# A change to a kernel

A Trainium2 kernel in raw Bass. Each change is traced through the code before it is run; then its result is given, and at the end why.

## The inputs

The reference program's inputs, by name, type and shape:

~~~text
L0_attn_x: float32 [8, 512, 256]
L0_attn_w_qkv: float32 [256, 768]
L0_attn_w_out: float32 [256, 256]
L0_attn_decay_param: float32 [16]
L0_ffn_router_w: float32 [32, 256]
L0_ffn_router_b: float32 [32]
L0_ffn_gate_w: float32 [32, 192, 256]
L0_ffn_up_w: float32 [32, 192, 256]
L0_ffn_down_w: float32 [32, 256, 192]
L0_ffn_shared_gate_w: float32 [192, 256]
L0_ffn_shared_up_w: float32 [192, 256]
L0_ffn_shared_down_w: float32 [256, 192]
~~~

## The kernel

This version passes the check below. Parts that the changes do not touch are left out, as marked.

~~~python
import concourse.bass as bass
from concourse import mybir
from contextlib import ExitStack
def moe_block(nc, x, w_qkv, w_out, decay_param, router_w, router_b, w_early, w_late, out):
    f32, f16, i32, u32 = mybir.dt.float32, mybir.dt.float16, mybir.dt.int32, mybir.dt.uint32
    ALU = mybir.AluOpType
    ACT = mybir.ActivationFunctionType
    AX = mybir.AxisListType
    P = 128
    NB, S, H = x.shape
    T = NB * S
    NT = T // P
    TS = S // P
    HC = H // P
    HEADS = decay_param.shape[0]
    D = H // HEADS
    E = router_w.shape[0]
    I = (w_early.shape[2] - 3 * H + HC * P) // (2 * HC)
    K = 4
    LN_EPS = 1e-5
    DEN_EPS = 1e-6
    IC = I - P
    GU = 2 * I
    GUW = HC * 2 * GU
    DNW = 4 * H
    EW = GUW + DNW
    NE = E + 1
    PREP = 3
    EARLY = PREP * NB
    ROUTED = T * K // P + E - 1
    TILES = NT + ROUTED
    ROUND = 4
    DEEP = 16
    XG = 7
    BATCH = 8
    FEW = 4
    LISTED = (ROUTED + BATCH - 1) // BATCH * BATCH
    CAP = T + P
    ROW = 2 * H + 32
    ID_AT, SHARE_AT, EXP_AT = 2 * H, 2 * H + 8, 2 * H + 16
    SCALE = 1.8
    xv = x.rearrange("b (j p) h -> b p j h", p=P)
    ctx = ExitStack()
    with ctx:
        def sb(name, shape, dt):
            return ctx.enter_context(nc.sbuf_tensor(name, shape, dt))
        def ps(name, shape, dt=f32):
            return ctx.enter_context(nc.psum_tensor(name, shape, dt))
        def sem(name):
            return ctx.enter_context(nc.semaphore(name))
        ACCS = 3
        xrow = nc.dram_tensor("xrow_scratch", [T, ROW // 2], f32, kind="Internal").ap()
        xlist = nc.dram_tensor("xlist_scratch", [E * CAP, ROW // 2], f32, kind="Internal").ap()
        acc = [nc.dram_tensor(f"acc{n}_scratch", [T + P, H], f32, kind="Internal").ap() for n in range(ACCS)]
# ... lines 55 to 58 left out
        pad_block = nc.dram_tensor("pad_scratch", [P, ROW // 2], f32, kind="Internal").ap()
# ... lines 60 to 62 left out
        W = sb("W", [P, NE * EW], f16)
        LATE = (NE - EARLY) * EW // 2
        late = W[:, EARLY * EW:NE * EW].bitcast(f32)
        ARENA = 8448
        arena = sb("arena", [P, ARENA], f32)[:, :]
        def carver(region, size):
            at = [0]
            def carve(words):
                a = at[0]
                at[0] += words
                assert at[0] <= size, (at[0], size)
                return region[:, a:at[0]]
            return carve
# ... lines 76 to 78 left out
        wout_sb = carve(HC * H).rearrange("p (c n) -> p c n", c=HC)
        kv = [carve(S) for _ in range(HC)]
        kphi = [carve(S) for _ in range(HC)]
        qks = [carve(S) for _ in range(HC)]
        qphi = [carve(S) for _ in range(HC)]
        ksum = [carve(S) for _ in range(HC)]
        kvsum = [carve(S) for _ in range(HC)]
        attn_words = carve(HC * S)
        attnT = attn_words.rearrange("p (c t) -> p c t", c=HC)
        xn2 = attn_words.rearrange("p (j h) -> p j h", j=TS)
        rden_rows = attn_words.rearrange("p (j h) -> p j h", j=TS)
        xn = carve(TS * H).rearrange("p (j h) -> p j h", j=TS)
        head_sums = carve(P // D)
        minus16 = carve(P // 2).bitcast(f16)
        rden = carve(TS * HEADS)
        less = carve(TS)
        shift = carve(TS)
        wqkv_in = W[:, (EARLY - PREP) * EW:(EARLY - PREP) * EW + 2 * HC * 3 * H].bitcast(f32).rearrange("p (c n) -> p c n", c=HC)
        carve = carver(arena, ARENA)
        nat = carve(PREP * (3 * H + HC * (I + IC))).rearrange("p (e w) -> p e w", e=PREP)
        gu_nat = nat[:, :, 0:3 * H].rearrange("p e (m h) -> p e m h", m=3)
        dn_nat = nat[:, :, 3 * H:].rearrange("p e (c i) -> p e c i", c=HC)
        row_words = carve(TS * H).rearrange("p (j h) -> p j h", j=TS)
        rows = row_words.bitcast(f16)
        x_sb = [carve(TS * H).rearrange("p (j h) -> p j h", j=TS) for _ in range(2)]
        x1_sb = carve(TS * H).rearrange("p (j h) -> p j h", j=TS)
        xT2 = [carve(H).bitcast(f16).rearrange("p (s c t) -> p s c t", s=2, c=HC) for _ in range(2)]
        carve = carver(arena, ARENA)
        STAGES = 2
        PART_AT = [0, GU, 2 * GU, 2 * GU + 2 * H]
        PARTS = len(PART_AT) - 1
        stage = [[carve(PART_AT[p + 1] - PART_AT[p]) for p in range(PARTS)] for _ in range(STAGES)]
        owner_all = carve(LISTED)
        owner_i = carve(LISTED)[0:1].bitcast(i32)
        row_i = carve(LISTED)[0:1].bitcast(i32)
        counts, tiles, tile_end = carve(E), carve(E), carve(E)
        at_end, step_up = carve(E), carve(E)
        ended = [carve(E) for _ in range(2)]
        half_word = carve(I)
        matched, share, token = carve(DEEP * K), carve(DEEP), carve(DEEP).bitcast(i32)
        STAGED = PREP * (3 * H + HC * (I + IC))
        carve = carver(arena[:, STAGED:], ARENA - STAGED)
        y_sb = [carve(H) for _ in range(ROUND)]
        xg_words = [carve(ROW // 2) for _ in range(XG)]
        xg = [words.bitcast(f16) for words in xg_words]
        xT = [carve(H).bitcast(f16).rearrange("p (s c t) -> p s c t", s=2, c=HC) for _ in range(2)]
# ... lines 125 to 133 left out
        decay = sb("decay", [P, HC], f32)
# ... lines 135 to 143 left out
        before = sb("before", [P, P], f16)
# ... lines 145 to 157 left out
        LISTS = 4
# ... lines 159 to 183 left out
        psN = [psK, psQ]
        psO = psT[2][:, 3 * P // 2:]
        psA = [bank[:, 0:3 * P // 2].bitcast(f16) for bank in (psV, psT[2])]
        psY = [psD[:, 0, 0:H], psD[:, 1, 0:H]]
        consts_loaded = sem("consts_loaded")
        wqkv_loaded, wqkv_hi, wqkv_lo = sem("wqkv_loaded"), sem("wqkv_hi"), sem("wqkv_lo")
        wout_loaded, wout_scaled = sem("wout_loaded"), sem("wout_scaled")
        x_loaded = [sem(f"x_loaded{n}") for n in range(2)]
        residual_loaded = sem("residual_loaded")
        wstage_loaded = [sem(f"wstage_loaded{q}") for q in range(PREP)]
        minus_made = sem("minus_made")
        x1_stored = sem("x1_stored")
        xrow_stored = sem("xrow_stored")
        setup_pool = sem("setup_pool")
        consts_made = sem("consts_made")
        setup_mm = sem("setup_mm")
        setup_act = sem("setup_act")
        setup_dve = sem("setup_dve")
        ln_stats = [sem(f"ln_stats{n}") for n in range(2)]
        ln_aggr = [sem(f"ln_aggr{n}") for n in range(2)]
        ln_vare = [sem(f"ln_vare{n}") for n in range(2)]
        ln_rstd = [sem(f"ln_rstd{n}") for n in range(2)]
        ln_less, ln_shift = sem("ln_less"), sem("ln_shift")
        ln_words_made = sem("ln_words_made")
        xn_ready = sem("xn_ready")
        xn_transposed = sem("xn_transposed")
        xnT_hi, xn_less, xnT_ready = sem("xnT_hi"), sem("xn_less"), sem("xnT_ready")
        k_ready, q_ready, v_ready = sem("k_ready"), sem("q_ready"), sem("v_ready")
        k_acted, q_acted = sem("k_acted"), sem("q_acted")
        kphi_done, kv_done, ksum_done = sem("kphi_done"), sem("kv_done"), sem("ksum_done")
        qphi_done, kvsum_done = sem("qphi_done"), sem("kvsum_done")
        qks_done, qks_made, qkv_done = sem("qks_done"), sem("qks_made"), sem("qkv_done")
        den_ready = sem("den_ready")
        den_clipped, den_inverted = sem("den_clipped"), sem("den_inverted")
        rden_spread, rden_turned = sem("rden_spread"), sem("rden_turned")
        attn_done = sem("attn_done")
        proj_ready = sem("proj_ready")
# ... lines 221 to 258 left out
        def shared_tile(t):
            return 0 <= t < NT
        def routed_tile(t):
            return NT <= t < TILES
        def a_tile(t):
            return 0 <= t < TILES
        def listed(j):
            return rows_listed[j % LISTS], 16 * K * (j // LISTS + 1)
        LIST_FROM = [0, 0, 0] + [15 * n for n in range(NB - 2)] + [89]
        FETCHED = [(LIST_FROM[b] + 7) // K for b in range(NB + 2)]
        PADDED = [E * max(b - 1, 0) // (NB - 2) for b in range(NB + 1)]
        def y_sent(t):
            if shared_tile(t):
                return y_kept[t % ROUND], 16 * (t // ROUND + 1)
            return y_stored[t % ROUND], 16 * ((t - NT) // ROUND + 1)
        class Step:
            def __init__(self, b):
                self.b = b
                self.past, self.before, self.now, self.after = 2 <= b, 1 <= b <= NB, b < NB, b < NB - 1
        def steps(do):
            for b in range(NB + 1):
                do(Step(b))
        def wait_apart(eng, semaphore, value, place):
            eng.wait_ge(semaphore, value)
            nc.vector.memset(carrier[:, place:place + 1], 0.0)
        BANK_ORDER = [("xn2", 3, -2), ("prep", 7, -1), ("prep", 8, -1), ("prep", 0, 0), ("prep", 1, 0), ("prep", 2, 0), ("prep", 3, 0), ("prep", 4, 0),
                      ("rank", 0, -2), ("prep", 5, 0), ("prep", 6, 0), ("xn2", 0, -1), ("xn2", 1, -1), ("xn2", 2, -1)]
        BANK = {("prep", 0): 2, ("prep", 1): 0, ("prep", 2): 1, ("prep", 3): 2, ("prep", 4): 0, ("prep", 5): 1, ("rank", 0): 2,
                ("xn2", 0): 0, ("xn2", 1): 1, ("xn2", 2): 0, ("xn2", 3): 1, ("prep", 6): 2, ("prep", 7): 0, ("prep", 8): 1}
        def bank_of(kind, n):
            return psT[BANK[kind, n]]
        def rank_bank(b):
            return psV if b < NB - 2 else bank_of("rank", 0)
        def evacuated(kind, n, b):
            if kind == "rank":
                return picks_ranked, b + 1
            if kind == "prep":
                return prep_lo, 9 * b + n + 1
            return xT2_ready, TS * b + n + 1
        def uses_bank(kind, b):
            return (NB - 2 if kind == "rank" else 0) <= b < NB
        def wait_bank(eng, kind, n, b):
            at = [use[0:2] for use in BANK_ORDER].index((kind, n))
            at_step = b - BANK_ORDER[at][2]
            for step_no in range(at_step, at_step - 4, -1):
                for other, m, d in reversed(BANK_ORDER[:at] if step_no == at_step else BANK_ORDER):
                    if uses_bank(other, step_no + d) and BANK[other, m] == BANK[kind, n]:
                        eng.wait_ge(*evacuated(other, m, step_no + d))
                        return
        def load_expert(eng, b, q):
            eng.dma_start(nat[:, q], w_early[PREP * b + q]).then_inc(wstage_loaded[q], 16)
        def staged(b):
            return 16 * (b + 1)
        LATE_N = NE - EARLY
        IN_LAST_PASS = STAGES * PARTS
        def late_part(t):
            k = t - 2 - (t - 2) // 4
            return divmod(IN_LAST_PASS + k, PARTS) if 2 <= t and t % 4 != 1 and IN_LAST_PASS + k < PARTS * LATE_N else None
        WS = 256.0
        QKV_ORDER = (1, 0, 2)
        @block.sync
        def _(sp):
            row_at = [[sp.alloc_register(f"row_at{half}_{n}") for n in range(BATCH)] for half in range(2)]
            row_of = [0] * TILES
            def rows_of(batch):
                sp.load(row_at[batch % 2], row_i[0:1, BATCH * batch:BATCH * (batch + 1)])
                for n, r in enumerate(row_at[batch % 2][0:ROUTED - BATCH * batch]):
                    row_of[NT + BATCH * batch + n] = sp.snap(r, min_val=0, max_val=E * CAP - P)
            def load_late(n, p):
                if n >= STAGES:
                    sp.wait_ge(late_lo, PARTS * (n - STAGES) + p + 1)
                sp.dma_start(stage[n % STAGES][p], w_late[n][:, PART_AT[p]:PART_AT[p + 1]]).then_inc(late_loaded[n % STAGES][p], 16)
            def load_tile(t):
                c = t % XG
                if t >= XG:
                    sp.wait_ge(x_turned, t - XG + 1)
                    if routed_tile(t - XG):
                        sp.wait_ge(share_picked, t - XG - NT + 1)
                if shared_tile(t):
                    sp.dma_start(xg_words[c][:, 0:H], xrow_tiles[t][:, 0:H]).then_inc(xg_loaded[c], 16)
                else:
                    if t == NT:
                        for j in range(NT - LISTS, NT):
                            sp.wait_ge(*listed(j))
                        sp.wait_ge(pads_listed, 16 * E)
                    if (t - NT) % BATCH == 0:
                        rows_of((t - NT) // BATCH)
                    sp.dma_start(xg_words[c], xlist[bass.ds(row_of[t], P)]).then_inc(xg_loaded[c], 16)
            sp.dma_start(x_sb[0], xv[0]).then_inc(x_loaded[0], 16)
            sp.dma_start(wqkv_in, w_qkv.rearrange("(c p) n -> p c n", p=P)).then_inc(wqkv_loaded, 16)
            sp.dma_start(x_sb[1], xv[1]).then_inc(x_loaded[1], 16)
            for q in range(PREP):
                load_expert(sp, 0, q)
# ... lines 352 to 355 left out
            def store_payload(b):
                sp.wait_ge(ids_made, b + 1)
                sp.wait_ge(share_done, b + 1)
                sp.dma_start(xrow_v[b][:, :, H:ROW // 2], payload).then_inc(pay_stored, 16)
            FIRST = XG
            def load_list(j):
                if j >= LISTS:
                    sp.wait_ge(*listed(j - LISTS))
                if j == 0:
                    sp.wait_ge(pad_stored, 16)
                sp.wait_ge(xrow_stored, 16 * (j // TS + 1))
                sp.wait_ge(pay_stored, 16 * (j // TS + 1))
                sp.dma_start(list_row[j % LISTS][:, :], xrow_tiles[j]).then_inc(list_loaded[j % LISTS], 16)
            def step(st):
                b = st.b
                if b >= 3:
                    for j in range(FETCHED[b], FETCHED[b] + 2):
                        load_list(j)
                if 1 <= b < NB:
                    sp.wait_ge(prep_transposed, 9 * b)
                    load_expert(sp, b, 2)
                if st.after:
                    sp.wait_ge(prep_transposed, 9 * b + 3)
                    load_expert(sp, b + 1, 0)
                if b == NB:
                    sp.wait_ge(prep_transposed, 9 * NB)
                    for n in range(STAGES):
                        for p in range(PARTS):
                            load_late(n, p)
                    sp.wait_ge(xn_ready, TS * NB)
                    for t in range(FIRST):
                        load_tile(t)
                if st.before:
                    sp.wait_ge(x1_done, 2 * b)
                    sp.dma_start(x1_v[b - 1], x1_sb).then_inc(x1_stored, 16)
                if st.after:
                    sp.wait_ge(prep_transposed, 9 * b + 6)
                    load_expert(sp, b + 1, 1)
                if st.before:
                    sp.wait_ge(split_done, 2 * b)
                    sp.dma_start(xrow_v[b - 1][:, :, 0:H], row_words).then_inc(xrow_stored, 16)
                if st.now:
                    if not st.before:
                        sp.wait_ge(setup_mm, 1)
                    else:
                        sp.wait_ge(x1_stored, 16 * b)
                    sp.dma_start(x1_sb, xv[b]).then_inc(residual_loaded, 16)
                if st.past:
                    store_payload(b - 2)
# ... lines 405 to 418 left out
            AHEAD = XG - 1
# ... lines 420 to 444 left out
        def w_halves(e, part):
            off = 2 * part * GU if part < HC else GUW
            width = GU if part < HC else 2 * H
            return W[:, e * EW + off:e * EW + off + width], W[:, e * EW + off + width:e * EW + off + 2 * width], width
        @block.gpsimd
        def _(pool):
# ... lines 451 to 478 left out
            def kv_sum_product(b, c):
                if c == 0:
                    pool.wait_ge(qphi_done, HC * b + HC)
                pool.wait_ge(kvsum_done, HC * b + c + 1)
                nc.gpsimd.tensor_tensor(kvsum[c], qphi[c], kvsum[c], ALU.mult).then_inc(qkv_done, 1)
            def root(n, b):
                pool.wait_ge(ln_vare[n], b + 1)
                if n == 0 and b >= 1:
                    pool.wait_ge(xn_ready, TS * b)
                nc.gpsimd.tensor_tensor(rstd[n][:, :], vare[n][:, :], mhalf[:, :], ALU.pow).then_inc(ln_rstd[n], 1)
                if n == 0:
                    pool.wait_ge(ln_less, b + 1)
                    pool.wait_ge(ln_rstd[0], b + 1)
                    nc.gpsimd.tensor_tensor(shift, less, rstd[0][:, :], ALU.mult).then_inc(ln_shift, 1)
            def list_rows(a, z, paced=False):
                for n in range(a, z):
                    j = n // K
                    if paced:
                        pool.wait_ge(x_turned, (n - a) // 2 + 2)
                    if n % K == 0:
                        pool.wait_ge(list_loaded[j % LISTS], 16 * (j // LISTS + 1))
                        pool.wait_ge(dest_done, j // TS + 1)
                    nc.gpsimd.indirect_dma_start(xlist[:, :], bass.IndirectOffsetOnAxis(ap=dest[:, n:n + 1], axis=0),
                                                 list_row[j % LISTS][:, :], None).then_inc(rows_listed[j % LISTS], 16)
            def number_rows(b):
                if b >= 1:
                    pool.wait_ge(pay_stored, 16 * b)
                nc.gpsimd.iota(ids, [[P, TS], [0, 1]], base=P * TS * b, channel_multiplier=1).then_inc(ids_made, 1)
            def step(st):
                b = st.b
                def list_some(a, z):
                    if b >= 2:
                        list_rows(min(LIST_FROM[b] + a, LIST_FROM[b + 1]), min(LIST_FROM[b] + z, LIST_FROM[b + 1]))
# ... lines 512 to 536 left out
            for t in range(NT, TILES):
# ... lines 538 to 541 left out
                nc.gpsimd.indirect_dma_start(acc[t % ACCS][:, :], bass.IndirectOffsetOnAxis(ap=token[:, (t - NT) % DEEP:(t - NT) % DEEP + 1], axis=0),
                                             y_sb[t % ROUND], None, compute_op=ALU.add).then_inc(y_stored[t % ROUND], 16)
        @block.scalar
        def _(act):
# ... lines 546 to 549 left out
            def norm_in(b):
                act.wait_ge(ln_shift, b + 1)
                if b >= 1:
                    act.wait_ge(xn_transposed, HC * b)
                for j in range(TS):
                    nc.scalar.activation(xn[:, j], x_sb[b % 2][:, j], ACT.Identity, bias=shift[:, j:j + 1], scale=rstd[0][:, j:j + 1]).then_inc(xn_ready, 1)
            act.wait_ge(wqkv_loaded, 16)
            for which in QKV_ORDER:
                cols = slice(which * H, (which + 1) * H)
                nc.scalar.activation(wqkv[:, 0, :, cols], wqkv_in[:, :, cols], ACT.Copy, scale=WS).then_inc(wqkv_hi, 1)
            norm_in(0)
            act.wait_ge(setup_mm, 1)
            nc.scalar.activation(decay[:, :], psT[0][:, 0:HC], ACT.Exp, scale=-1.0).then_inc(setup_act, 1)
            nc.scalar.activation(head_sums, psT[1][:, 0:P].rearrange("p (h d) -> p h d", d=D)[:, :, 0], ACT.Copy).then_inc(setup_act, 1)
            nc.scalar.activation(rb[:, :], psV[:, 0:E], ACT.Copy).then_inc(setup_act, 1)
            nc.scalar.activation(rwT[:, :, 0, :], psD[:, 0, 0:HC * E].rearrange("p (c e) -> p c e", c=HC), ACT.Copy).then_inc(setup_act, 1)
            nc.scalar.activation(minus16, ident32[:, :], ACT.Copy, scale=-1 / WS).then_inc(minus_made, 1)
            act.wait_ge(wout_loaded, 16)
            nc.scalar.activation(wout_sb, wout_sb, ACT.Copy, scale=1 / (WS * WS)).then_inc(wout_scaled, 1)
            def act_tile(t):
                if t == 0:
# ... lines 571 to 576 left out
                if a_tile(t - 1):
                    u = (t - 1) % 2
                    act.wait_ge(a_turned, t)
                    nc.scalar.activation(aT[u].rearrange("p n t -> p (n t)"), psA[u], ACT.Copy).then_inc(aT_done, 1)
                if a_tile(t):
                    act.wait_ge(a_done, t + 1)
                    nc.scalar.activation(halves[t % 2][:, 0:I], act32[t % 2], ACT.Copy).then_inc(a_hi_done, 1)
                if a_tile(t - 2):
                    if t == 2:
# ... lines 586 to 589 left out
                    if routed_tile(t - 2):
                        act.wait_ge(share_picked, t - 2 - NT + 1)
                        nc.scalar.activation(y_sb[(t - 2) % ROUND], psY[t % 2], ACT.Copy, scale=share[:, (t - 2 - NT) % DEEP:(t - 2 - NT) % DEEP + 1]).then_inc(y_done, 1)
                    else:
                        nc.scalar.activation(y_sb[(t - 2) % ROUND], psY[t % 2], ACT.Copy, scale=1 / WS).then_inc(y_done, 1)
                if late_part(t):
                    if t == 2:
# ... lines 597 to 600 left out
            def late_high(n, p):
                act.wait_ge(late_loaded[n % STAGES][p], 16 * (n // STAGES + 1))
                hi, _, _ = w_halves(EARLY + n, p)
                nc.scalar.activation(hi, stage[n % STAGES][p], ACT.Copy, scale=WS).then_inc(late_hi, 1)
            def share_out(b):
                act.wait_ge(share_shifted, b + 1)
                nc.scalar.activation(shares, shares, ACT.Exp).then_inc(share_exp, 1)
            def xn_out_high(b):
                if b >= 1:
                    act.wait_ge(v_ready, HC * b)
                for c in range(HC):
                    act.wait_ge(xn_transposed, HC * b + c + 1)
                    nc.scalar.activation(xnT[:, 0, c, :], psN[c][:, :], ACT.Copy, scale=WS).then_inc(xnT_hi, 1)
            def xn_out_low(b, c):
                act.wait_ge(xn_less, HC * b + c + 1)
                nc.scalar.activation(xnT[:, 1, c, :], psN[c][:, :], ACT.Copy, scale=WS).then_inc(xnT_ready, 1)
            def rows_hi(b, h):
                act.wait_ge(xn2_ready, TS * b + 2 * h + 2)
                nc.scalar.activation(rows[:, 2 * h:2 * h + 2, 0:H], xn2[:, 2 * h:2 * h + 2], ACT.Copy).then_inc(hi_done, 1)
            def prep_high(b, n):
                act.wait_ge(prep_transposed, 9 * b + n + 1)
                dst, _, width = w_halves(PREP * b + n // 3, n % 3)
                nc.scalar.activation(dst, bank_of("prep", n)[:, 0:width], ACT.Copy, scale=WS).then_inc(prep_hi, 1)
            def prep_low(b, n):
                act.wait_ge(prep_less, 9 * b + n + 1)
                _, dst, width = w_halves(PREP * b + n // 3, n % 3)
                nc.scalar.activation(dst, bank_of("prep", n)[:, 0:width], ACT.Copy, scale=WS).then_inc(prep_lo, 1)
            def k_parts(b, c):
                act.wait_ge(k_ready, HC * b + c + 1)
                if b >= 1:
                    act.wait_ge(kvsum_done, HC * (b - 1) + c + 1)
                nc.scalar.activation(kv[c], psK[:, :], ACT.Exp, scale=1 / (WS * WS))
                nc.scalar.activation(kphi[c], psK[:, :], ACT.Relu, scale=1 / (WS * WS)).then_inc(k_acted, 1)
            def q_parts(b, c):
                act.wait_ge(q_ready, HC * b + c + 1)
                if b >= 1:
                    act.wait_ge(qkv_done, HC * (b - 1) + c + 1)
                nc.scalar.activation(qks[c], psQ[:, :], ACT.Exp, scale=1 / (WS * WS))
                nc.scalar.activation(qphi[c], psQ[:, :], ACT.Relu, scale=1 / (WS * WS)).then_inc(q_acted, 1)
            def spread_reciprocals(b):
                act.wait_ge(den_inverted, b + 1)
                if b >= 1:
                    act.wait_ge(split_done, 2 * b)
                nc.scalar.activation(attn_words.rearrange("p (n d) -> p n d", d=D), rden[:, :].unsqueeze(2).to_broadcast([P, TS * HEADS, D]), ACT.Copy).then_inc(rden_spread, 1)
            def xT2_out(b, j):
                act.wait_ge(xn2_transposed, TS * b + j + 1)
                if TS * b + j >= 2:
                    act.wait_ge(logits_ready, TS * b + j - 1)
                nc.scalar.activation(xT2[j % 2].rearrange("p s c t -> p (s c t)"),
                                     bank_of("xn2", j)[:, 0:H].bitcast(f16), ACT.Copy).then_inc(xT2_ready, 1)
            def step(st):
                b = st.b
                if st.now:
                    k_parts(b, 0)
                if st.before:
                    prep_low(b - 1, 6)
                    prep_high(b - 1, 7)
                    spread_reciprocals(b - 1)
                    prep_high(b - 1, 8)
                if st.now:
                    prep_high(b, 0)
                if st.before:
                    prep_low(b - 1, 7)
                    prep_low(b - 1, 8)
                if st.now:
                    prep_low(b, 0)
                    prep_high(b, 1)
                    prep_high(b, 2)
                if st.after:
                    norm_in(b + 1)
                if b + 2 < NB:
                    act.wait_ge(xn_ready, TS * (b + 1))
                    act.dma_start(x_sb[b % 2], xv[b + 2]).then_inc(x_loaded[b % 2], 16)
                if st.now:
                    prep_low(b, 1)
                    q_parts(b, 0)
                    prep_low(b, 2)
                    prep_high(b, 3)
                    k_parts(b, 1)
                    prep_high(b, 4)
                    prep_low(b, 3)
                    prep_high(b, 5)
                    q_parts(b, 1)
                if st.past:
                    share_out(b - 2)
                if b == NB:
                    for n in range(STAGES):
                        for p in range(PARTS):
                            late_high(n, p)
# ... lines 690 to 717 left out
        def _(dve):
            def norm_stats(n, src, b):
                for j in range(TS):
                    nc.vector.bn_stats(stats[n][:, j], src[:, j]).then_inc(ln_stats[n], 1)
                wait_apart(dve, ln_stats[n], TS * b + TS, n)
                for j in range(TS):
                    nc.vector.bn_aggr(mv[n][:, j], stats[n][:, j]).then_inc(ln_aggr[n], 1)
            def norm_vare(n, b):
                if n == 0 and b >= 1:
                    dve.wait_ge(ln_shift, b)
                wait_apart(dve, ln_aggr[n], TS * b + TS, 2 + n)
                nc.vector.tensor_tensor(vare[n][:, :], mv[n][:, :, 1], eps_words[:, :], ALU.add).then_inc(ln_vare[n], 1)
            def norm_less(b):
                if b >= 1:
                    dve.wait_ge(ln_shift, b)
                dve.wait_ge(ln_aggr[0], TS * b + TS)
                nc.vector.tensor_tensor(less, mv[0][:, :, 0], minus_words[:, :], ALU.mult).then_inc(ln_less, 1)
            nc.vector.memset(eps_words[:, :], LN_EPS).then_inc(ln_words_made, 1)
            nc.vector.memset(minus_words[:, :], -1.0).then_inc(ln_words_made, 1)
            dve.wait_ge(ln_words_made, 2)
            dve.wait_ge(x_loaded[0], 16)
            norm_stats(0, x_sb[0], 0)
            norm_vare(0, 0)
            norm_less(0)
            for n, which in enumerate(QKV_ORDER):
                cols = slice(which * H, (which + 1) * H)
                dve.wait_ge(wqkv_hi, n + 1)
                nc.vector.scalar_tensor_tensor(wqkv[:, 1, :, cols], wqkv_in[:, :, cols], WS, wqkv[:, 0, :, cols], ALU.mult, ALU.subtract).then_inc(wqkv_lo, 1)
            dve.wait_ge(setup_act, 4)
            nc.vector.tensor_scalar(decay[:, :], decay[:, :], 1.0, None, ALU.add).then_inc(setup_dve, 1)
            nc.vector.tensor_tensor(rwT[:, :, 1, :], psD[:, 0, 0:HC * E].rearrange("p (c e) -> p c e", c=HC),
                                    rwT[:, :, 0, :], ALU.subtract).then_inc(setup_dve, 1)
            dve.wait_ge(setup_dve, 2)
            nc.vector.memset(logits[:, :, :], 0.0).then_inc(logits_done, 1)
            nc.vector.reciprocal(decay[:, :], decay[:, :]).then_inc(setup_dve, 1)
            dve.wait_ge(setup_dve, 3)
            def norm(n, dst, src, b, done):
                dve.wait_ge(ln_rstd[n], b + 1)
                for j in range(TS):
                    nc.vector.tensor_scalar(dst[:, j], src[:, j], mv[n][:, j, 0:1], rstd[n][:, j:j + 1],
                                            ALU.subtract, ALU.mult).then_inc(done, 1)
            def add_logits(b):
                dve.wait_ge(logits_ready, TS * (b + 1))
                nc.vector.tensor_tensor(logits[:, :, :], psD[:, 1, 0:TS * E].rearrange("p (j e) -> p j e", e=E),
                                        rb[:, :].unsqueeze(1).to_broadcast([P, TS, E]), ALU.add).then_inc(logits_done, 1)
            def clip(b):
                dve.wait_ge(den_ready, b + 1)
                nc.vector.tensor_scalar(rden[:, :], psD[:, 0, 0:TS * HEADS], DEN_EPS, None, ALU.max).then_inc(den_clipped, 1)
            def invert(b):
                dve.wait_ge(den_clipped, b + 1)
                nc.vector.reciprocal(rden[:, :], rden[:, :]).then_inc(den_inverted, 1)
            def largest(b):
                wait_apart(dve, logits_done, b + 2, 4)
                for j in range(TS):
                    nc.vector.max(top8[:, j], logits[:, j]).then_inc(top_done, 1)
            def largest_at(b):
                wait_apart(dve, top_done, TS * (b + 1), 5)
                for j in range(TS):
                    nc.vector.max_index(idx8[:, j], top8[:, j], logits[:, j]).then_inc(topi_done, 1)
            def split_rows(b):
                for h in range(2):
                    part = slice(2 * h, 2 * h + 2)
                    dve.wait_ge(hi_done, 2 * b + h + 1)
                    dve.wait_ge(xn2_ready, TS * b + 2 * h + 2)
                    nc.vector.tensor_tensor(rows[:, part, H:2 * H], xn2[:, part], rows[:, part, 0:H], ALU.subtract).then_inc(split_done, 1)
            def phi_k(b, c):
                dve.wait_ge(k_acted, HC * b + c + 1)
                nc.vector.scalar_tensor_tensor(kphi[c], kv[c], 1.0, kphi[c], ALU.min, ALU.add).then_inc(kphi_done, 1)
            def phi_q(b, c):
                dve.wait_ge(q_acted, HC * b + c + 1)
                nc.vector.scalar_tensor_tensor(qphi[c], qks[c], 1.0, qphi[c], ALU.min, ALU.add).then_inc(qphi_done, 1)
            def k_sum(b, c):
                n = HC * b + c
                dve.wait_ge(kphi_done, n + 1)
                nc.vector.tensor_tensor_scan(ksum[c], decay[:, c:c + 1].to_broadcast([P, S]), kphi[c], 0.0, ALU.mult, ALU.add).then_inc(ksum_done, 1)
            def k_times_v(b, c):
                dve.wait_ge(v_ready, HC * b + c + 1)
                dve.wait_ge(kphi_done, HC * b + c + 1)
                if not (isinstance(b, int) and b == 0):
                    dve.wait_ge(attn_done, HC * b)
                nc.vector.tensor_tensor(kv[c], psV[:, :], kphi[c], ALU.mult).then_inc(kv_done, 1)
            def kv_sum(b, c):
                dve.wait_ge(kv_done, HC * b + c + 1)
                nc.vector.tensor_tensor_scan(kvsum[c], decay[:, c:c + 1].to_broadcast([P, S]), kv[c], 0.0, ALU.mult, ALU.add).then_inc(kvsum_done, 1)
            def attend(b, c):
                if c == 0:
                    dve.wait_ge(rden_turned, b + 1)
                    dve.wait_ge(qkv_done, HC * (b + 1))
                nc.vector.tensor_tensor(attnT[:, c, :], kvsum[c], psD[:, c, :], ALU.mult).then_inc(attn_done, 1)
            def add_residual(b, h):
                if h == 0:
                    dve.wait_ge(residual_loaded, 16 * (b + 1))
                dve.wait_ge(proj_ready, 2 * b + h + 1)
                nc.vector.tensor_tensor(x1_sb[:, 2 * h:2 * h + 2], psD[:, h, :].rearrange("p (j h) -> p j h", h=H),
                                        x1_sb[:, 2 * h:2 * h + 2], ALU.add).then_inc(x1_done, 1)
            def step(st):
                b = st.b
                if st.after:
                    dve.wait_ge(x_loaded[(b + 1) % 2], 16 * ((b + 1) // 2 + 1))
                    norm_stats(0, x_sb[(b + 1) % 2], b + 1)
                if st.past:
                    largest(b - 2)
# ... lines 820 to 846 left out
                if st.now:
                    phi_q(b, 0)
                    dve.wait_ge(ksum_done, HC * b + 1)
                    dve.wait_ge(qphi_done, HC * b + 1)
                    nc.vector.tensor_tensor(qks[0], qphi[0], ksum[0], ALU.mult).then_inc(qks_done, 1)
                if st.before:
                    norm_vare(1, b - 1)
# ... lines 854 to 869 left out
                if st.now:
                    phi_q(b, 1)
                    k_times_v(b, 1)
                    dve.wait_ge(ksum_done, HC * b + HC)
                    dve.wait_ge(qphi_done, HC * b + HC)
                    nc.vector.tensor_tensor(qks[1], qphi[1], ksum[1], ALU.mult).then_inc(qks_made, 1)
                    kv_sum(b, 0)
                    kv_sum(b, 1)
# ... lines 878 to 889 left out
            def link(instruction):
                links[0] += 1
                instruction.then_inc(chain, 1)
                dve.wait_ge(chain, links[0])
            def choose(b):
                v = nc.vector
                if b >= 1:
                    dve.wait_ge(pay_stored, 16 * b)
                v.tensor_tensor(shares, top8[:, :, 0:K], top8[:, :, 0:1].to_broadcast([P, TS, K]), ALU.subtract).then_inc(share_shifted, 1)
                dve.wait_ge(topi_done, TS * (b + 1))
                v.tensor_copy(row_experts, idx8[:, :, 0:K]).then_inc(exps_done, 1)
            def count_rows(b):
                v = nc.vector
                dve.wait_ge(exps_done, b + 1)
                v.tensor_tensor(picks_v, iota_e[:, :].unsqueeze(1).unsqueeze(1).to_broadcast([P, TS, K, E]),
                                row_experts.unsqueeze(3).to_broadcast([P, TS, K, E]), ALU.is_equal).then_inc(picks_made, 1)
                dve.wait_ge(picks_made, b + 1)
                link(v.tensor_tensor(paired, picks_v[:, :, 0:2], picks_v[:, :, 2:K], ALU.add))
                v.tensor_tensor(taken[:, :, :], paired[:, :, 0], paired[:, :, 1], ALU.add).then_inc(taken_done, 1)
                dve.wait_ge(taken_done, b + 1)
                v.tensor_tensor(seen[(b + 1) % 2][:, :, :], seen[b % 2][:, :, :], taken[:, :, :], ALU.add).then_inc(seen_done, 1)
            picks_v = picks[:, :].rearrange("p (j k e) -> p j k e", j=TS, k=K)
            ranked = picks[:, :].bitcast(mybir.dt.int16)
            ranked_v = ranked.rearrange("p (j k e) -> p j k e", j=TS, k=K)
            def rank_picks(b):
                v = nc.vector
                dve.wait_ge(rank_ready, b + 1)
                v.tensor_tensor(ranked_v, picks_v, rank_bank(b)[:, 0:TS * E].rearrange("p (j e) -> p j e", j=TS).unsqueeze(2).to_broadcast([P, TS, K, E]),
                                ALU.mult).then_inc(picks_ranked, 1)
                dve.wait_ge(picks_ranked, b + 1)
                v.tensor_reduce(rank[:, :], ranked.rearrange("p (n e) -> p n e", e=E), AX.X, ALU.add).then_inc(rank_done, 1)
            def place(b):
                v = nc.vector
                dve.wait_ge(rank_done, b + 1)
                v.scalar_tensor_tensor(dest[:, TS * K * b:TS * K * (b + 1)].rearrange("p (j k) -> p j k", k=K), row_experts, float(CAP), rank[:, :].rearrange("p (j k) -> p j k", k=K),
                                       ALU.mult, ALU.add).then_inc(dest_done, 1)
                dve.wait_ge(share_exp, b + 1)
                link(v.tensor_reduce(share_sum[:, :], shares, AX.X, ALU.add))
                link(v.reciprocal(share_sum[:, :], share_sum[:, :]))
                v.scalar_tensor_tensor(shares, shares, SCALE / WS, share_sum[:, :].unsqueeze(2).to_broadcast([P, TS, K]),
                                       ALU.mult, ALU.mult).then_inc(share_done, 1)
            def count_tiles():
                v = nc.vector
                dve.wait_ge(counts_ready, 1)
                v.tensor_copy(counts[:, :], psD[:, 0, 0:E]).then_inc(counts_kept, 1)
                dve.wait_ge(counts_kept, 1)
                link(v.tensor_scalar(tiles_i[:, :], counts[:, :], -1.0, None, ALU.add))
                link(v.tensor_scalar(tiles_i[:, :], tiles_i[:, :], P.bit_length() - 1, None, ALU.arith_shift_right))
            def end_tiles():
                v = nc.vector
                v.scalar_tensor_tensor(at_end[:, :], iota_e[:, :], float(CAP), counts[:, :], ALU.mult, ALU.add)
                link(v.tensor_copy(tiles[:, :], tiles_i[:, :]))
                link(v.tensor_tensor_scan(tile_end[:, :], one[:, :].to_broadcast([P, E]), tiles[:, :], 0.0, ALU.mult, ALU.add))
                link(v.scalar_tensor_tensor(at_end[:, :], tile_end[:, :], -float(P), at_end[:, :], ALU.mult, ALU.add))
                link(v.tensor_tensor(step_up[:, 0:E - 1], at_end[:, 1:E], at_end[:, 0:E - 1], ALU.subtract))
            def own_tiles(n):
                v = nc.vector
                link(v.tensor_scalar(ended[n][:, :], tile_end[:, :], row[:, n:n + 1], None, ALU.is_le, ALU.add, accum_out=owner[:, n:n + 1]))
                link(v.tensor_tensor(ended[n][:, 0:E - 1], ended[n][:, 0:E - 1], step_up[:, 0:E - 1], ALU.mult))
                link(v.tensor_reduce(first[:, n:n + 1], ended[n][:, 0:E - 1], AX.X, ALU.add))
            def place_tiles():
                v = nc.vector
                link(v.scalar_tensor_tensor(first[:, :], row[:, :], float(P), first[:, :], ALU.mult, ALU.add))
                link(v.tensor_scalar(first[:, :], first[:, :], at_end[:, 0:1], None, ALU.add))
                v.scalar_tensor_tensor(first_row[:, :], owner[:, :], float(E), first[:, :], ALU.is_lt, ALU.mult).then_inc(owner_done, 1)
            def tables_out():
                v = nc.vector
                dve.wait_ge(owner_turned, 1)
                link(v.tensor_copy(owner_all[:, :], psO[:, 0:LISTED]))
                v.tensor_scalar(owner_i[:, :], owner_all[0:1, :], float(E - 1), float(EW), ALU.min, ALU.mult).then_inc(tables_done, 1)
                v.tensor_copy(row_i[:, :], psO[0:1, LISTED:2 * LISTED]).then_inc(tables_done, 1)
            def turn_out(t):
                if t == 0:
                    dve.wait_ge(x1_stored, 16 * NB)
                dve.wait_ge(x_turned, t + 1)
                nc.vector.tensor_copy(xT[t % 2].rearrange("p s c t -> p (s c t)"), psX[t % 2]).then_inc(xT_done, 1)
            def share_pick(t):
                if routed_tile(t):
                    if t - NT >= DEEP:
                        dve.wait_ge(y_done, t - DEEP + 1)
                        dve.wait_ge(*y_sent(t - DEEP))
                    n = (t - NT) % DEEP
                    came = xg[t % XG]
                    nc.vector.tensor_copy(token[:, n:n + 1], came[:, ID_AT:ID_AT + 2].bitcast(i32)).then_inc(token_copied, 1)
                    nc.vector.scalar_tensor_tensor(matched[:, n * K:(n + 1) * K], came[:, EXP_AT:EXP_AT + 2 * K].bitcast(f32), owner_all[:, t - NT:t - NT + 1],
                                                   came[:, SHARE_AT:SHARE_AT + 2 * K].bitcast(f32), ALU.is_equal, ALU.mult,
                                                   accum_out=share[:, n:n + 1]).then_inc(share_picked, 1)
# ... lines 977 to 1008 left out
            def late_low(n, p):
                dve.wait_ge(late_hi, PARTS * n + p + 1)
                hi, lo, _ = w_halves(EARLY + n, p)
                nc.vector.scalar_tensor_tensor(lo, stage[n % STAGES][p], WS, hi, ALU.mult, ALU.subtract).then_inc(late_lo, 1)
# ... lines 1013 to 1032 left out
            def xn_in(b, c):
                pe.wait_ge(xn_ready, TS * b + TS)
                if b >= 1:
                    pe.wait_ge((k_acted, q_acted)[c], HC * b)
                for j in range(TS):
                    last = nc.tensor.matmul(psN[c][:, j * P:(j + 1) * P], xn[:, j, c * P:(c + 1) * P], ident32[:, :],
                                            start=(j == 0), stop=(j == TS - 1), is_transpose=True)
                last.then_inc(xn_transposed, 1)
            def xn_minus_high(b):
                if b == 0:
                    pe.wait_ge(minus_made, 1)
                for c in range(HC):
                    pe.wait_ge(xnT_hi, HC * b + c + 1)
                    nc.tensor.matmul(psN[c][:, :], minus16, xnT[:, 0, c, :], start=False, stop=True, skip_group_check=True).then_inc(xn_less, 1)
# ... lines 1047 to 1063 left out
            def prep_minus_high(b, n):
                pe.wait_ge(prep_hi, 9 * b + n + 1)
                hi, _, width = w_halves(PREP * b + n // 3, n % 3)
                nc.tensor.matmul(bank_of("prep", n)[:, 0:width], minus16, hi, start=False, stop=True, skip_group_check=True).then_inc(prep_less, 1)
# ... lines 1068 to 1084 left out
            def count():
                pe.wait_ge(seen_done, NB)
                pe.wait_ge(logits_done, NB + 1)
                for j in range(TS):
                    last = nc.tensor.matmul(psD[:, 0, 0:E], ones16, seen[NB % 2][:, j, :], start=(j == 0), stop=(j == TS - 1))
                last.then_inc(counts_ready, 1)
            def turn_owners():
                pe.wait_ge(owner_done, 1)
                for n in range(2):
                    width = min(P, LISTED - n * P)
                    nc.tensor.matmul(psO[:, n * P:n * P + width], owner[:, n:n + 1].to_broadcast([P, P]), ident32[:, 0:width], start=True, stop=True)
                    last = nc.tensor.transpose(psO[0:1, LISTED + n * P:LISTED + n * P + width], first_row[0:width, n:n + 1] if width < P else first_row[:, n:n + 1], ident32[0:width, 0:width])
                last.then_inc(owner_turned, 1)
            def turn_in(t):
                pe.wait_ge(xg_loaded[t % XG], 16 * (t // XG + 1))
                for n in range(2 * HC):
                    last = nc.tensor.transpose(psX[t % 2][:, n * P:(n + 1) * P], xg[t % XG][:, n * P:(n + 1) * P], ident16[:, :])
                last.then_inc(x_turned, 1)
            expert_at = [[pe.alloc_register(f"expert_at{half}_{n}") for n in range(FEW)] for half in range(2)]
            at_of = [0] * TILES
            def experts_of(batch):
                pe.load(expert_at[batch % 2], owner_i[0:1, FEW * batch:FEW * (batch + 1)])
                for n, r in enumerate(expert_at[batch % 2][0:ROUTED - FEW * batch]):
                    at_of[NT + FEW * batch + n] = pe.snap(r, min_val=0, max_val=(E - 1) * EW)
            def weights(t, off, width, height=P):
                if shared_tile(t):
                    return W[0:height, off:off + width]
                return W[0:height, bass.ds(at_of[t] + (EW + off), width)]
# ... lines 1113 to 1161 left out
            def hold_clock(n, bank=psV[:, :]):
                for _ in range(n):
                    nc.tensor.matmul(bank, ident16[:, :], W[:, 0:S], start=True, stop=True)
            def project(dst, b, c, which, acted, ready):
                if HC * b + c >= 1:
                    pe.wait_ge(acted, HC * b + c)
                n = 0
                for sx, sw in ((0, 0), (0, 1), (1, 0)):
                    if sx == 1 and c == 0 and which == 1:
                        pe.wait_ge(xnT_ready, HC * b + HC)
                    for h in range(HC):
                        last = nc.tensor.matmul(dst[:, :], wqkv[:, sw, h, which * H + c * P:which * H + (c + 1) * P], xnT[:, sx, h, :],
                                                start=(n == 0), stop=(n == 3 * HC - 1))
                        n += 1
                last.then_inc(ready, 1)
            def keys(b, c):
                if c == 0:
                    pe.wait_ge(xnT_ready, HC * b + 1)
                project(psK, b, c, 1, k_acted, k_ready)
            def queries(b, c):
                project(psQ, b, c, 0, q_acted, q_ready)
            def values(b, c):
                if c == 1 and b >= 2:
                    pe.wait_ge(picks_ranked, b - 1)
                project(psV, b, c, 2, kv_done, v_ready)
            def turn_reciprocals(b):
                pe.wait_ge(rden_spread, b + 1)
                pe.wait_ge(logits_done, b + 1)
                for c in range(HC):
                    for j in range(TS):
                        last = nc.tensor.transpose(psD[:, c, j * P:(j + 1) * P], rden_rows[:, j, c * P:(c + 1) * P], ident32[:, :])
                last.then_inc(rden_turned, 1)
            def attention_out(b, h):
                if b == 0:
                    pe.wait_ge(wout_scaled, 1)
                pe.wait_ge(attn_done, HC * (b + 1))
                for j in range(2 * h, 2 * h + 2):
                    for c in range(HC):
                        last = nc.tensor.matmul(psD[:, h, (j % 2) * H:(j % 2 + 1) * H], attnT[:, c, j * P:(j + 1) * P],
                                                wout_sb[:, c, :], start=(c == 0), stop=(c == HC - 1))
                last.then_inc(proj_ready, 1)
            def turn_rows(b, j):
                pe.wait_ge(split_done, 2 * b + j // 2 + 1)
                wait_bank(pe, "xn2", j, b)
                bank = bank_of("xn2", j)[:, 0:H].bitcast(f16)
                for s in range(2):
                    for c in range(HC):
                        last = nc.tensor.transpose(bank[:, (s * HC + c) * P:(s * HC + c + 1) * P],
                                                   rows[:, j, s * H + c * P:s * H + (c + 1) * P], ident16[:, :])
                last.then_inc(xn2_transposed, 1)
# ... lines 1212 to 1292 left out
            def route(b, j):
                pe.wait_ge(xT2_ready, TS * b + j + 1)
                if j == 0:
                    pe.wait_ge(x1_done, 2 * (b + 1))
                n = 0
                for sx, sw in ((0, 0), (0, 1), (1, 0)):
                    for c in range(HC):
                        last = nc.tensor.matmul(psD[:, 1, j * E:(j + 1) * E], xT2[j % 2][:, sx, c, :], rwT[:, c, sw, :],
                                                start=(n == 0), stop=(n == 3 * HC - 1))
                        n += 1
                last.then_inc(logits_ready, 1)
            def den(b):
                pe.wait_ge(qks_done, b + 1)
                pe.wait_ge(qks_made, b + 1)
                if b >= 1:
                    pe.wait_ge(x1_done, 2 * b)
                for c in range(HC):
                    for j in range(TS):
                        n = j * HEADS + c * P // D
                        last = nc.tensor.matmul(psD[:, 0, n:n + P // D], qks[c][:, j * P:(j + 1) * P], head_sums, start=True, stop=True)
                last.then_inc(den_ready, 1)
# ... lines 1314 to 1323 left out
_INS = ['L0_attn_x', 'L0_attn_w_qkv', 'L0_attn_w_out', 'L0_attn_decay_param', 'L0_ffn_router_w', 'L0_ffn_router_b',
        'L0_ffn_gate_w', 'L0_ffn_up_w', 'L0_ffn_down_w', 'L0_ffn_shared_gate_w', 'L0_ffn_shared_up_w', 'L0_ffn_shared_down_w']
_OUTS = [((8, 512, 256), 'float32')]
def turned_blocks(gate, up, down):
    import numpy as _np
    n, i, h = gate.shape
    gu = _np.concatenate([gate, up], axis=1).reshape(n, 2 * i, h // 128, 128).transpose(0, 3, 2, 1).reshape(n, 128, -1)
    turned = down.transpose(0, 2, 1)
    return _np.concatenate([gu, turned[:, :128], _np.concatenate([turned[:, 128:], turned[:, 128:]], axis=1)], axis=2)
def row_blocks(gate, up, down):
    import numpy as _np
    n, i, h = gate.shape
    gu = _np.concatenate([gate, up], axis=1).reshape(n, 2 * i // 128, 128, h).transpose(0, 2, 1, 3).reshape(n, 128, -1)
    dn = _np.concatenate([down, down[:, :, 128:]], axis=2).reshape(n, h // 128, 128, -1).transpose(0, 2, 1, 3).reshape(n, 128, -1)
    return _np.concatenate([gu, dn], axis=2)
def kernel(**inputs):
# ... lines 1340 to 1348 left out
    for name in _INS[:6] + ['w_early', 'w_late']:
        a = _np.ascontiguousarray(given[name])
        arrays[f"in_{name}_dram"] = a
        args.append(nc.dram_tensor(f"in_{name}_dram", a.shape, _mybir.dt.from_np(a.dtype), kind="ExternalInput").ap())
    for i, (shape, dtype) in enumerate(_OUTS):
        dt = _mybir.dt.from_np(_np.dtype(dtype))
        args.append(nc.dram_tensor(f"out_{i}_dram", shape, dt, kind="ExternalOutput").ap())
# ... lines 1356 to 1360 left out
~~~

## The check

Each version is built for the chip and then run in the instruction-level simulator with its race detector on. The run must end, and the outputs must be finite and agree with the reference within bounds. A version can fail by a data race, a semaphore race, a deadlock, NaN or inf, wrong values, a read of memory that it has not written, or a refusal by the build. The simulator fills memory that was never written with NaN and refuses most reads of bytes that still belong to an earlier tile. The race detector takes semaphore waits and drains, with what follows from them, as order. Queue order serves between TensorE's matmuls and transposes, except in the row-tile case below; on another engine it does not order a compute instruction's write after an earlier compute instruction's read, whatever the distance. It also counts as data races, when nothing orders them, two engines on one PSUM bank and 32-partition quadrant, reads included; two matmuls from different row tiles of one tiling mode into one bank and quadrant; and two Pool instructions in which different Q7 cores both read or both write the same 16 partitions, the cores being counted from each operand's start partition. A wait on an engine's compute instruction covers its earlier compute instructions. Most reads of SBUF or PSUM bytes last written under another tensor's name are refused, padding included.

## Change 1, to the kernel above

~~~diff
--- before.py
+++ after.py
@@ -94,6 +94,7 @@
         less = carve(TS)
         shift = carve(TS)
         wqkv_in = W[:, (EARLY - PREP) * EW:(EARLY - PREP) * EW + 2 * HC * 3 * H].bitcast(f32).rearrange("p (c n) -> p c n", c=HC)
+        decays = W[:, (EARLY - 1) * EW:(EARLY - 1) * EW + 2 * HC * S].bitcast(f32).rearrange("p (c t) -> p c t", c=HC)
         carve = carver(arena, ARENA)
         nat = carve(PREP * (3 * H + HC * (I + IC))).rearrange("p (e w) -> p e w", e=PREP)
         gu_nat = nat[:, :, 0:3 * H].rearrange("p e (m h) -> p e m h", m=3)
@@ -103,6 +104,7 @@
         x_sb = [carve(TS * H).rearrange("p (j h) -> p j h", j=TS) for _ in range(2)]
         x1_sb = carve(TS * H).rearrange("p (j h) -> p j h", j=TS)
         xT2 = [carve(H).bitcast(f16).rearrange("p (s c t) -> p s c t", s=2, c=HC) for _ in range(2)]
+        last_decays = x_sb[NB % 2].rearrange("p j h -> p (j h)").rearrange("p (c t) -> p c t", c=HC)
         carve = carver(arena, ARENA)
         STAGES = 2
         PART_AT = [0, GU, 2 * GU, 2 * GU + 2 * H]
@@ -199,6 +201,7 @@
         setup_mm = sem("setup_mm")
         setup_act = sem("setup_act")
         setup_dve = sem("setup_dve")
+        decays_made, decays_moved = sem("decays_made"), sem("decays_moved")
         ln_stats = [sem(f"ln_stats{n}") for n in range(2)]
         ln_aggr = [sem(f"ln_aggr{n}") for n in range(2)]
         ln_vare = [sem(f"ln_vare{n}") for n in range(2)]
@@ -668,6 +671,9 @@
                     prep_high(b, 2)
                 if st.after:
                     norm_in(b + 1)
+                if b == NB - 2:
+                    act.wait_ge(decays_made, 1)
+                    nc.scalar.activation(last_decays[:, :, :], decays[:, :, :], ACT.Copy).then_inc(decays_moved, 1)
                 if b + 2 < NB:
                     act.wait_ge(xn_ready, TS * (b + 1))
                     act.dma_start(x_sb[b % 2], xv[b + 2]).then_inc(x_loaded[b % 2], 16)
@@ -751,6 +757,8 @@
             nc.vector.memset(logits[:, :, :], 0.0).then_inc(logits_done, 1)
             nc.vector.reciprocal(decay[:, :], decay[:, :]).then_inc(setup_dve, 1)
             dve.wait_ge(setup_dve, 3)
+            nc.vector.tensor_copy(decays[:, :, :], decay[:, :].unsqueeze(2).to_broadcast([P, HC, S])).then_inc(decays_made, 1)
+            dve.wait_ge(decays_made, 1)
             def norm(n, dst, src, b, done):
                 dve.wait_ge(ln_rstd[n], b + 1)
                 for j in range(TS):
@@ -788,8 +796,10 @@
                 nc.vector.scalar_tensor_tensor(qphi[c], qks[c], 1.0, qphi[c], ALU.min, ALU.add).then_inc(qphi_done, 1)
             def k_sum(b, c):
                 n = HC * b + c
+                if n == HC * (NB - 1):
+                    dve.wait_ge(decays_moved, 1)
                 dve.wait_ge(kphi_done, n + 1)
-                nc.vector.tensor_tensor_scan(ksum[c], decay[:, c:c + 1].to_broadcast([P, S]), kphi[c], 0.0, ALU.mult, ALU.add).then_inc(ksum_done, 1)
+                nc.vector.tensor_tensor_scan(ksum[c], (decays if b < NB - 1 else last_decays)[:, c], kphi[c], 0.0, ALU.mult, ALU.add).then_inc(ksum_done, 1)
             def k_times_v(b, c):
                 dve.wait_ge(v_ready, HC * b + c + 1)
                 dve.wait_ge(kphi_done, HC * b + c + 1)
@@ -798,7 +808,7 @@
                 nc.vector.tensor_tensor(kv[c], psV[:, :], kphi[c], ALU.mult).then_inc(kv_done, 1)
             def kv_sum(b, c):
                 dve.wait_ge(kv_done, HC * b + c + 1)
-                nc.vector.tensor_tensor_scan(kvsum[c], decay[:, c:c + 1].to_broadcast([P, S]), kv[c], 0.0, ALU.mult, ALU.add).then_inc(kvsum_done, 1)
+                nc.vector.tensor_tensor_scan(kvsum[c], (decays if b < NB - 1 else last_decays)[:, c], kv[c], 0.0, ALU.mult, ALU.add).then_inc(kvsum_done, 1)
             def attend(b, c):
                 if c == 0:
                     dve.wait_ge(rden_turned, b + 1)
~~~

### Trace

1. Hunks in order.
   - `decays`: an f32 view of W at expert slot EARLY-1, shape [P, HC, S].
   - `last_decays`: a view of `x_sb[NB % 2]` in the arena.
   - Two semaphores, `decays_made` and `decays_moved`.
   - ScalarE step b == NB-2: a wait and a copy from `decays` to `last_decays`.
   - VectorE setup: a broadcast `tensor_copy` into `decays`, and a wait on it.
   - `k_sum`: a wait at n == HC*(NB-1), and a new first operand.
   - `kv_sum`: a new first operand.

2. Sizes. x is (8, 512, 256), so NB=8, S=512, H=256, TS=4, HC=2, EARLY=24. `gu_nat` has 3 blocks of 128 rows for 2I, so I=192, IC=64, GU=384 and EW=1536+1024=2560. `decays` covers f16 columns 58880 to 60928, while slot 23 spans 58880 to 61440. `wqkv_in` covers 53760 to 56832, and `late` starts at 61440. `decays` touches neither. Nothing new is allocated.

3. Operands. `decay[:, :].unsqueeze(2).to_broadcast([P, HC, S])` reads [128,2,512] with step 0, and the destination is 1024 f32 words at an aligned address. All 1024 words are written. `last_decays` merges 4*256 contiguous words and splits them 2*512. `[:, c]` is [128,512], the shape of the old broadcast operand. In both scans each SBUF input starts at partition 0, so the differing-quadrant hazard does not arise. The value is the same per column, and the ScalarE Copy has no scale or bias and stays in fp32. The tensor names remain W and arena on both the writing and reading sides.

4. First write and reads of `decays`. The reciprocal increments `setup_dve` to 3, and `dve.wait_ge(setup_dve, 3)` precedes the copy. `dve.wait_ge(decays_made, 1)` precedes every scan, and ScalarE waits on the same value. Each new semaphore has one increment from one instruction, so no wait can be met by a different one.

5. Can prep overwrite slot 23 too early? `w_halves(PREP * b + n // 3, ...)` gives 23 only for b=7 with n=6,7,8. Part 0 covers 0 to 768 of the slot, part 1 covers 768 to 1536, and part 2 covers 1536 to 2560. VectorE reads `decays` for b=0..6 only. Its last reader is `kv_sum(6,1)`, which brings `kvsum_done` to 14. ScalarE's `k_parts(7,1)` waits `kvsum_done >= HC*6+1+1 = 14`. It appears in the printed part of step 7, where no n=6 call of batch 7 precedes it. The VectorE reads are closed, since a wait on VectorE's later instruction covers the `k_sum` calls before it.

6. ScalarE itself reads `decays` in step 6 and writes slot 23 in step 7 or 8. Queue order alone does not serve for that write after a read. In step 7, `prep_high(7,0)` follows the copy and increments `prep_hi` to 64. `prep_minus_high(7,0)` waits `prep_hi >= 64` and increments `prep_less`. `prep_low(7,0)` waits `prep_less >= 64`. So ScalarE holds a wait derived from its own later instruction, which covers the copy, before any n=6 write of batch 7.

7. Is `x_sb[0]` free when the copy writes it? Batch 6 is the last in `x_sb[0]`: the load issued at b=4 fills it, and `b + 2 < NB` fails at b=6. Its readers are `norm_stats(0, x_sb[0], 6)` and `norm_in(6)`, both in step 5. The printed `xn_ready` wait at b=5 is for 24, which does not cover batch 6's four activations. Does anything else? `norm_in(7)`, just before the copy, waits `xn_transposed >= 14`. `xn_in(6,1)` supplies that after `pe.wait_ge(xn_ready, 28)`. Thus all of `norm_in(6)` is complete. VectorE's stats for batch 6 precede `ln_aggr`, `ln_less` and `ln_shift` 7, which `norm_in(6)` awaited. The DMA that filled the buffer is covered by the `x_loaded` wait before those stats.

8. Does the new VectorE wait deadlock? `k_sum(7,0)` has n=14 and waits `decays_moved >= 1`. The copy follows `norm_in(7)` in ScalarE step 6, which needs `ln_shift` 8 (fed by step 6 normalisation of batch 7) and `xn_transposed` 14 (batch 6). Neither needs a batch 7 scan. The `kv_sum(7, .)` calls come after `phi_q(7,1)` and after a wait on `ksum_done` 16, and so after the moved wait.

9. Arena reuse after `last_decays`. `nat` ends at 3840, `row_words` at 4864, and `x_sb[0]` is 4864 to 5888. In the tile layout, `y_sb` is 3840 to 4864 and `xg_words` start at 4864 in pieces of 272. Slots 0, 1, 2 and the first 208 words of slot 3 (5680 to 5952) land on `last_decays`. SP issues `load_tile(0..6)` in step 8 after `prep_transposed >= 72` and `xn_ready >= 32`. `xn_ready` 32 was enough for x itself, but the new copy follows `norm_in(7)` and the scans of batch 7 follow that. Can the loads overtake `kv_sum(7,1)`?

10. Following `prep_transposed` 72: this is `("prep", 8)` of batch 7, placed in step 8. For it `wait_bank` uses bank 1; the preceding user is `("xn2", 3, -2)`, giving batch 6 and `xT2_ready >= 28`. `xT2_out(6,3)` waits `xn2_transposed` 28, and `turn_rows(6,3)` waits `split_done >= 14`. That is the second half of `split_rows(6)` on VectorE, in step 7. If it is placed after `kv_sum(7,1)`, the wait covers both scans. `split_rows` sits in omitted lines of `step`.

11. Placement of `split_rows(6)`. It needs `hi_done` from `rows_hi(6, .)`. ScalarE's printed step 7 runs through `q_parts(7,1)` without `rows_hi`, so that call lies in the omitted tail. VectorE's `phi_q(7,1)` waits on `q_acted` from the same `q_parts(7,1)`, then goes through `qks_made` and the two `kv_sum` calls to an omitted tail. This fits `split_rows(6)` in that tail, after the scans, but the printed lines do not prove it. `den(7)` adds only `ksum_done` through `qks_made`, not the last two scans.

12. A correction to step 9: the copy's own write adds no separate hazard. `k_sum(7,0)` awaits it, and `qks_made` and everything later on VectorE cover it. Only the two `kv_sum(7, .)` reads depend on the omitted placement. `load_late` writes words 0 to 2560 and misses the region. `xT` starts at 6768, also clear of it.

13. Weighing. The lifetimes in slot 23, the reuse of `x_sb[0]` and the shapes all close on printed lines. The riskiest access is `kv_sum(7,1)` reading `last_decays` against SP's load into `xg_words[1..3]`. The line that would close it is `pe.wait_ge(split_done, 2 * b + j // 2 + 1)` behind `xT2_ready` 28 and `prep_transposed` 72, given the likely place of `split_rows`. A data race there is the main alternative. The forecast is a pass.

Verdict before the run: it passes the check (chance of passing: 80 in 100).

### Result

The version failed with a data race.

~~~text
RaceCondition: Single-core race (core 0)
WRITE(arena) without proper synchronization with prior op READ(arena) which is DVE instruction #500, but this WRITE is only synchronized with DVE instructions through #499. The current op is SDMA packets on HWDGE queue of SP (qSPDynamicHW) engines 0,1,2,3,4,5,6,7,8,9,10,11,12,13,14,15 (#127 on engine 0).
Prior Instruction I-7351 : DVE TensorScalarPtr wait:S[kv_done]>=15 out=[dt.float32@W_set+38912:[[42240, 128], [1, 512]]] in=[dt.float32@arena_set+4864:[[8448, 128], [1, 512]], 0, dt.float32@W_set+33792:[[42240, 128], [1, 512]]] op0=AluOpType.mult reverse0=False op1=AluOpType.add reverse1=False apply_transpose=False is_tensor_scalar_addr=False is_scalar_tensor_tensor=True is_tensor_tensor_scan=True negate_second_output=False  update:S[kvsum_done]++1
Current Instruction I-302 :  SP DMACopy wait:S[xn_ready]>=32 out=[dt.float32@arena_set+4864:[[8448, 128], [1, 256]]] in=[dt.float32@xrow_scratch_set:[[272, 128], [1, 256]]] queue=qSPDynamicHW mode=Copy oob_is_err=True cce_op=AluOpType.bypass single_packet=False ant_dge_precooked=True  update:S[xg_loaded0]+=16
~~~

## Trying a fix

Steps 9 and 12 located it: DVE #500, `kvsum_done` scan with `kv_done>=15`, is `kv_sum(7,0)` reading `last_decays` at 4864; SP's `xg_loaded0` load overwrites it, ordered only through #499. `kv_sum(7,1)` is equally exposed. SP must await both scans, `kvsum_done` 16, before its first tile load.

~~~diff
--- before.py
+++ after.py
@@ -387,4 +387,5 @@
                             load_late(n, p)
                     sp.wait_ge(xn_ready, TS * NB)
+                    sp.wait_ge(kvsum_done, HC * NB)
                     for t in range(FIRST):
                         load_tile(t)
~~~

`kvsum_done` reaches 16 only with `kv_sum(7,1)`, so the wait covers both last reads before any tile load on SP. A deadlock is unlikely: the load already depended on DVE #499, and `k_times_v(7,1)`, which supplies `kv_done` 16, stands before the scans. No count or space changes. What remains is a fault in a left-out part that the first race hid, most likely around slot 23; the printed waits appear to close that. Chance of passing: 90 in 100.

The patched version passed the check.

The run confirms that waiting for `kvsum_done` 16 closes the race on `last_decays` and brings no deadlock in the simulator; the patched version was not run on a chip. The patch cures the fault and keeps the whole change. It gives up the overlap of the first tile loads with the last two scans, also for `xg_words[4..6]`, which lie outside `last_decays`.

## Why change 1 failed

The deciding rule is the check's: only semaphore waits, drains and what follows from them order a DMA's write after another engine's read. The Trainium skill calls the engines independent, and unsynchronised access to the same memory a real hazard. A chip could therefore scan with rows of `xrow_scratch` as decay factors whenever the load lands early.

In the passing kernel the scans read `decay`, which has its own buffer, and this arena region held only x, whose last ScalarE reader `sp.wait_ge(xn_ready, TS * NB)` covers.

The trace in hindsight. Steps 9 and 12 found the right pair of accesses. Step 11 leaned on the placement of `split_rows(6)` after both `kv_sum` calls of batch 7, admitted that this was not proved, and step 13 still forecast a pass.

Step 10 took a long route through `wait_bank` and missed that SP itself, in its own step 7, runs `sp.wait_ge(split_done, 2 * b)` for 14. Had the assumed placement held, that wait alone would have covered both scans. The race on the first of them shows that it did not hold.

The printed waits could be followed directly. `kvsum_done` 15 and 16 are awaited in `kv_sum_product`, whose product feeds `attend` and then `x1_done` 16. SP waits for `x1_done` 16 only after the first `load_tile(t)` calls, and `k_parts` waits for at most 14. No printed wait on the SP path covered the last two scans. TensorE's step and parts of VectorE's are left out, so the printed lines alone could not settle the matter; the message does. A forecast of 80 in 100 gave too little weight to that open question. The patched version supplies that wait and passes.

To carry over. When a longer-lived value is moved into a buffer that a DMA later reuses, list the value's last readers and find the wait before that DMA which covers each; the wait that covered the buffer's old contents says nothing about the new readers.
